# A change to a kernel

A Trainium2 kernel in raw Bass. Each change is traced through the code before it is run; then its result is given, and at the end why.

## The inputs

The reference program's inputs, by name, type and shape:

~~~text
x: float32 [32, 128, 256]
ctx_1024: float32 [32, 128, 256]
g_xattn: float32 [1]
g_ffn: float32 [1]
L0_xattn_Wi: float32 [256, 256]
L0_xattn_bi: float32 [256]
L0_xattn_Wg: float32 [256, 256]
L0_xattn_bg: float32 [256]
L0_xattn_A: float32 [256, 256]
L0_xattn_Bm: float32 [256, 256]
L0_xattn_Wo: float32 [256, 256]
L0_xattn_bo: float32 [256]
L0_xattn_decay: float32 [1, 16, 1]
L0_ffn_W1: float32 [1024, 256]
L0_ffn_b1: float32 [1024]
L0_ffn_W2: float32 [256, 1024]
L0_ffn_b2: float32 [256]
~~~

## The kernel

This version passes the check below. Parts that the changes do not touch are left out, as marked.

~~~python
import concourse.bass as bass
from concourse import mybir
from contextlib import ExitStack
def build(nc, x_in, x_rows_in, ctx_in, wsq_in, w1_in, w2_in, cols_in, rows_in, out):
    f32 = mybir.dt.float32
    f32r = mybir.dt.float32r
    f16 = mybir.dt.float16
    bf16 = mybir.dt.bfloat16
    i32 = mybir.dt.int32
    ALU = mybir.AluOpType
    ACT = mybir.ActivationFunctionType
    AX = mybir.AxisListType
    P = 128
    NC, _, TILES, D = x_in.shape
    K = D // P
    B = ctx_in.shape[3]
    T = ctx_in.shape[4]
    N = B * T
    F = w1_in.shape[2] // P
    PAIRS = F // 2
# ... lines 21 to 28 left out
    assert K == 2 and T * B * K <= 512 and TILES * P == N and F % 2 == 0 and NC % 2 == 0
    C_BI, C_BG, C_DECAY, C_B1 = 0, K, 2 * K, 3 * K
    C_GX, C_GF = 3 * K + F, 3 * K + F + 1
    NCOLS = 3 * K + F + 2
    WI, WG, BM, WA, WO = range(5)
    ctx = ExitStack()
    with ctx:
# ... lines 36 to 39 left out
        wsq = [sb(f"wsq{n}", [P, K, D]) for n in range(5)]
        wi_hi, wi_lo = sb("wi_hi", [P, K, D], f32r), sb("wi_lo", [P, K, D], f32r)
        wg_hi, wg_lo = sb("wg_hi", [P, K, D], f32r), sb("wg_lo", [P, K, D], f32r)
        bm_hi, bm_lo = sb("bm_hi", [P, K, D], f32r), sb("bm_lo", [P, K, D], f32r)
        aw_hi, aw_lo = sb("aw_hi", [P, K, D], f32r), sb("aw_lo", [P, K, D], f32r)
        a_hi, a_lo = sb("a_hi", [P, K, D], f16), sb("a_lo", [P, K, D], f16)
        wo_hi, wo_lo = sb("wo_hi", [P, K, D], f16), sb("wo_lo", [P, K, D], f16)
        w1_raw, w2_raw = sb("w1_raw", [P, K, F * P]), sb("w2_raw", [P, F, D])
        w1_q, w2_q = sb("w1_q", [P, K, F * P], bf16), sb("w2_q", [P, F, D], bf16)
        w_abs, unused = sb("w_abs", [P, 4, F * D // 2]), sb("unused", [P, 1])
        w_round = sb("w_round", [P, 2 * F * D])
        whole_up, whole_down = sb("whole_up", [P, 1]), sb("whole_down", [P, 1])
        cols = sb("cols", [P, NCOLS])
        rows = sb("rows", [P, 2, D])
        bo_g, b2_g = sb("bo_g", [P, D]), sb("b2_g", [P, D])
        b1_s = sb("b1_s", [P, F])
# ... lines 56 to 59 left out
        tops = sb("tops", [P, 3])
# ... lines 61 to 69 left out
        S_A, S_CH, I_CH, S_WO, S_X, S_H = (sc[:, n:n + 1] for n in range(6))
        gates = sb("gates", [P, 2])
        gate_sc = sb("gate_sc", [P, 2])
        gsum = sb("gsum", [P, 4])
# ... lines 74 to 80 left out
        keep = sb("keep", [P, K, B, T + 1])
# ... lines 82 to 90 left out
        inp_hi, inp_lo = sb("inp_hi", [P, K, N], f32r), sb("inp_lo", [P, K, N], f32r)
# ... lines 92 to 105 left out
        h_hi, h_lo = sb("h_hi", [P, F, N], f16), sb("h_lo", [P, F, N], f16)
        y = sb("y", [P, 2, TILES, D])
        end_hi, end_lo = sb("end_hi", [P, F, N], f16), sb("end_lo", [P, F, N], f16)
# ... lines 109 to 111 left out
        ret_ps, inp_ps = bank("ret_ps"), bank("inp_ps")
        hid_ps = [bank("hid_ps0"), bank("hid_ps1")]
        y_ps, att_ps = bank("y_ps"), bank("att_ps")
        cols_in_s, rows_in_s = sem("cols_in_s"), sem("rows_in_s")
        wsq_in_s = [sem(f"wsq_in{n}") for n in range(5)]
# ... lines 117 to 124 left out
        dve_prep = sem("dve_prep")
        act_prep = sem("act_prep")
        pool_prep = sem("pool_prep")
# ... lines 128 to 133 left out
        inp_sum, inp_set, inp_hi_set, inp_lo_set = sem("inp_sum"), sem("inp_set"), sem("inp_hi_set"), sem("inp_lo_set")
        gate_sum, gate_set = sem("gate_sum"), sem("gate_set")
# ... lines 136 to 164 left out
        def split(q):
            return upto(q) - 1
# ... lines 167 to 184 left out
        CHUNK, NEXT_CHUNK, THIRD, FOURTH = (0, 0), (0, 1), (0, 2), (0, 3)
        HIDDEN_SLOTS = (0, 1, 2, 4)
        LAST, NEXT = (0, NC - 1), (0, NC - 2)
        PAR = (NC - 1) % 2
        END_ATT, END_T, END_Y = (ret_ps, att_ps), (inp_ps, pre_ps[1 - PAR]), (inp_ps, ret_ps)
        FIRST_T, FIRST_INP = (ret_ps, att_ps), (inp_ps, hid_ps[0])
        FIRST_GATE, FIRST_PRE = (ret_ps, att_ps), (pre_ps[0], y_ps)
        HALF = T // TILES
        def rows_of(t):
            return slice(t * P, (t + 1) * P)
        def quarter(w, n):
            size = F * D // QUARTERS
            return w[:, :, :].rearrange("p k n -> p (k n)")[:, n * size:(n + 1) * size]
        def round_of(n):
            size = F * D // QUARTERS
            return w_round[:, n * size:(n + 1) * size]
        def step_cols(j):
            return slice(j * B, (j + 1) * B)
        QUARTERS = 4
# ... lines 204 to 210 stand in the diff
        WHOLES = [n for at in WHOLE_AT.values() for n in at]
        adone = {name: n + 1 for n, name in enumerate(APREP)}
        block = ctx.enter_context(nc.Block())
        @block.sync
        def _(sp):
            def load_norm(q):
                if exists(plus(q, -2)):
                    sp.wait_ge(xh1_set, upto(plus(q, -2)))
                    sp.wait_ge(squared, upto(plus(q, -2)))
                sp.dma_start(x_norm[:, q[1] % 2, :, :], x_rows_in[number(q)]).then_inc(x_norm_in[q[1] % 2], 16)
                sp.dma_start(cx[:, q[1] % 2, :, :, :], ctx_in[number(q)]).then_inc(cx_in[q[1] % 2], 16)
            sp.dma_start(x_norm[:, 0, 0, :], x_in[0][:, 0, :]).then_inc(early_x, 16)
            sp.dma_start(cx[:, 0, :, :, :], ctx_in[0]).then_inc(cx_in[0], 16)
            sp.dma_start(x_norm[:, 0, 1, :], x_in[0][:, 1, :]).then_inc(x_norm_in[0], 16)
            for n in (WA, WG, BM):
                sp.dma_start(wsq[n][:, :, :], wsq_in[n]).then_inc(wsq_in_s[n], 16)
# ... lines 227 to 234 left out
            def body(c):
                norm, project, chain, attend, ffn = stages(c)
# ... lines 237 to 254 left out
        def _(pool):
# ... lines 256 to 280 left out
            def whole_low(name, high, part, weight):
                pool.wait_ge(act_prep, adone[name])
                nc.gpsimd.tensor_tensor(part[:, :, :], wsq[weight][:, :, :], high[:, :, :].bitcast(f32),
                                        ALU.subtract).then_inc(pool_prep, 1)
# ... lines 285 to 294 left out
            whole_low("wi", wi_hi, wi_lo, WI)
            whole_low("wg", wg_hi, wg_lo, WG)
            pool.wait_ge(dve_prep, done["inv"])
            nc.gpsimd.tensor_scalar(S_WO, inv[:, 1:2], WEIGHT_TOP, None, ALU.mult)
            nc.gpsimd.tensor_scalar(S_X, inv[:, 2:3], HIDDEN_TOP / HIDDEN_SCALE, None, ALU.mult)
            nc.gpsimd.tensor_scalar(S_H, inv[:, 2:3], HIDDEN_TOP, None, ALU.mult).then_inc(pool_prep, 1)
            def body(c):
                norm, project, chain, attend, ffn = stages(c)
# ... lines 303 to 322 left out
                if chain and peeled != NC - 1:
                    if isinstance(c[0], int) and c[1] == 0:
                        pool.wait_ge(act_prep, adone["bo_b2"])
# ... lines 326 to 339 left out
        def _(act):
            act.dma_start(cols[:, :], cols_in).then_inc(cols_in_s, 16)
            act.dma_start(wsq[WI][:, :, :], wsq_in[WI]).then_inc(wsq_in_s[WI], 16)
            act.dma_start(wsq[WO][:, :, :], wsq_in[WO]).then_inc(wsq_in_s[WO], 16)
            act.wait_ge(const_set, 4)
            nc.scalar.activation(unused[:, :], ones[:, 0:1], ACT.Sigmoid)
            act.wait_ge(cols_in_s, 16)
            nc.scalar.activation(gates[:, :], cols[:, C_GX:C_GX + 2], ACT.Tanh).then_inc(act_prep, 1)
            def carry(q):
                act.wait_ge(r_set, upto(q))
                nc.scalar.copy(cx2[:, :, :, 0], r[:, :, :, T]).then_inc(r_carried, 1)
            def square(q):
                act.wait_ge(cx_in[q[1] % 2], landed(q))
                if exists(plus(q, -1)):
                    act.wait_ge(r_set, upto(plus(q, -1)))
                nc.scalar.activation(cx2[:, :, :, 1:T + 1], cx[:, q[1] % 2, :, :, :], ACT.Square).then_inc(squared, 1)
            act.wait_ge(dve_prep, done["zero"])
            for k in range(K):
                last = nc.scalar.activation(keep[:, k, :, 1:T + 1], keep[:, k, :, 1:T + 1], ACT.Identity,
# ... lines 359 to 364 stand in the diff
                                            accum_out=tops[:, n:n + 1])
            last.then_inc(act_prep, 1)
            def ret_high(q):
                act.wait_ge(ret_set, upto(q))
                nc.scalar.copy(ret_hi[:, :, :], ret[:, :, :]).then_inc(ret_hi_set, 1)
            def inp_out(q):
                act.wait_ge(inp_sum, upto(q))
                for m in range(K):
                    last = nc.scalar.activation(inp[:, m, :].rearrange("p (t b) -> p b t", t=T),
# ... lines 374 to 379 stand in the diff
                act.wait_ge(gate_sum, upto(q))
                for m in range(K):
                    last = nc.scalar.activation(gate[:, q[1] % 2, m, :], ret_ps[:, m * N:(m + 1) * N], ACT.Sigmoid,
                                                bias=cols[:, C_BG + m:C_BG + m + 1])
                last.then_inc(gate_set, 1)
            def first_inp(t):
                act.wait_ge((early_inp_sum, inp_sum)[t], 1)
                for m in range(K):
                    last = nc.scalar.activation(inp_first[:, m, rows_of(t)], FIRST_INP[t][:, m * P:(m + 1) * P], ACT.Identity,
                                                bias=cols[:, C_BI + m:C_BI + m + 1])
                last.then_inc((early_inp, inp_set)[t], 1)
            def first_scaled(t):
                act.wait_ge((early_inp_sum, inp_sum)[t], 1)
                act.wait_ge(dve_prep, done["bi_s"])
                for m in range(K):
                    last = nc.scalar.activation(inp_scaled[:, m, rows_of(t)], FIRST_INP[t][:, m * P:(m + 1) * P],
                                                ACT.Identity, bias=bi_s[:, m:m + 1], scale=S_CH)
                last.then_inc(early_scaled, 1)
            def first_gate(t):
                act.wait_ge((early_gate_sum, gate_sum)[t], 1)
                for m in range(K):
                    last = nc.scalar.activation(gate[:, 0, m, rows_of(t)], FIRST_GATE[t][:, m * P:(m + 1) * P],
                                                ACT.Sigmoid, bias=cols[:, C_BG + m:C_BG + m + 1])
                last.then_inc((early_gate, gate_set)[t], 1)
            def first_tanh(j):
                act.wait_ge(step_sum, j + 1)
                act.wait_ge(dve_prep, done["s_a"])
                sums = FIRST_PRE[j // HALF][:, 0:K * P].rearrange("p (k n) -> p k n", k=K)
                nc.scalar.activation(state[:, 0, :, step_cols(j)], sums[:, :, step_cols(j % HALF)],
                                     ACT.Tanh, scale=I_CH).then_inc(state_set, 1)
            def rest_high(q):
                act.wait_ge(rest_set, upto(q))
                nc.scalar.copy(rest_hi[:, :, :], rest[:, :, :]).then_inc(rest_hi_set, 1)
            def norm_apply(q):
                act.wait_ge(shifted1, upto(q) - (1 if q is NEXT_CHUNK else 2))
                act.wait_ge(xh1_t, upto(plus(q, -1)))
                act.wait_ge(x_norm_in[q[1] % 2], landed(q))
                for t in range(TILES):
                    last = nc.scalar.activation(xh1[:, t, :], x_norm[:, q[1] % 2, t, :], ACT.Identity,
                                                bias=shift1[:, t:t + 1], scale=rs1[:, t:t + 1])
                last.then_inc(xh1_set, 1)
# ... lines 421 to 436 left out
            def hidden_high(q, p):
                act.wait_ge(hid_set, upto(q, PAIRS, p + 1))
                nc.scalar.copy(h_hi[:, 2 * p:2 * p + 2, :], hid[:, p % 2, :, :]).then_inc(h_hi_set, 1)
# ... lines 440 to 444 left out
            def half_sum(n):
                w = (w1_raw[:, :, :].rearrange("p k n -> p (k n)") if n < 2 else
                     w2_raw[:, :, :].rearrange("p f n -> p (f n)"))
                act.wait_ge(w1_in_s[n] if n < 2 else w2_in_s, 16)
                size = F * D // 2
                return nc.scalar.activation(w_abs[:, n, :], w[:, n % 2 * size:(n % 2 + 1) * size], ACT.Abs,
                                            accum_out=gsum[:, n:n + 1])
            def scaled_high(high, weight, by):
                act.wait_ge(wsq_in_s[weight], 16)
                nc.scalar.mul(high[:, :, :], wsq[weight][:, :, :], by).then_inc(act_prep, 1)
            def whole(n):
                w, piece = n // QUARTERS, n % QUARTERS
                act.wait_ge(dve_prep, done["thr"])
                nc.scalar.activation(round_of(n), quarter((w1_raw, w2_raw)[w], piece), ACT.Identity,
                                     bias=whole_up[:, :], scale=per_mean[:, w:w + 1]).then_inc(rounded, 1)
            def ternary(n):
                w, piece = n // QUARTERS, n % QUARTERS
                act.wait_ge(rounded, WHOLES.index(n) + 1)
                nc.scalar.activation(quarter((w1_q, w2_q)[w], piece), round_of(n), ACT.Sign,
# ... lines 464 to 479 stand in the diff
            def end_normed_high(t):
                act.wait_ge(end_t, t + 1)
                nc.scalar.mul(xt_hi[:, PAR, :, rows_of(t)], END_T[t][:, 0:K * P].rearrange("p (k n) -> p k n", k=K),
                              S_X).then_inc(end_xt_hi, 1)
            def end_hidden(t, h):
                act.wait_ge(end_hid_sum, 2 * t + h + 1)
                if t == 0:
                    act.wait_ge(h_lo_set, upto(NEXT, PAIRS, PAIRS - 1 + h))
                else:
                    act.wait_ge(end_h_lo, h + 1)
                whole = hid[:, h, :, :].rearrange("p u n -> p (u n)")
                for u in range(4):
                    last = nc.scalar.activation(whole[:, u * P:(u + 1) * P], hid_ps[h][:, u * P:(u + 1) * P], ACT.Relu,
                                                bias=b1_s[:, 4 * h + u:4 * h + u + 1], scale=HIDDEN_SCALE)
                last.then_inc(end_hid, 1)
                act.wait_ge(end_hid, 2 * t + h + 1)
# ... lines 496 to 520 stand in the diff
                nc.scalar.mul(b2_g[:, :], rows[:, 1, :], gates[:, 1:2])
                nc.scalar.mul(bo_g[:, :], rows[:, 0, :], gates[:, 0:1]).then_inc(act_prep, 1)
                act.wait_ge(pool_prep, pdone["sc"])
                scaled_high(wo_hi, WO, S_WO)
            def prepare(j):
                for n in WHOLE_AT.get((1, j), ()):
                    whole(n)
                for n in SIGN_AT.get((1, j), ()):
                    ternary(n)
            def second():
                state_high(CHUNK)
                tanh_step(NEXT_CHUNK, 0)
                ret_high(THIRD)
                half_sum(1)
                tanh_step(NEXT_CHUNK, 1)
                half_sum(2)
                half_sum(3).then_inc(act_prep, 1)
# ... lines 538 to 543 stand in the diff
                tanh_step(NEXT_CHUNK, 4)
                gate_out(THIRD)
                prepare(4)
                tanh_step(NEXT_CHUNK, 5)
                rest_high(THIRD)
                carry(THIRD)
                square(FOURTH)
                prepare(5)
                tanh_step(NEXT_CHUNK, 6)
                normed_high(CHUNK)
                norm_apply(FOURTH)
                prepare(6)
                tanh_step(NEXT_CHUNK, 7)
                prepare(7)
            def body(c):
                norm, project, chain, attend, ffn = stages(c)
                peeled = c[1] if isinstance(c[0], int) else None
                if attend:
                    state_high(attend)
                for j in range(T):
                    if chain:
                        tanh_step(chain, j)
                    if j == 1 and project:
                        ret_high(project)
                    if j in HIDDEN_SLOTS and ffn:
                        hidden(ffn, HIDDEN_SLOTS.index(j))
                        hidden_high(ffn, HIDDEN_SLOTS.index(j))
                    if j == T // TILES and peeled == NC - 1:
# ... lines 572 to 577 stand in the diff
                        if norm:
                            carry(project)
                            square(norm)
                    if j == 6:
                        if project:
                            rest_high(project)
                        if attend:
                            normed_high(attend)
                        if norm:
                            norm_apply(norm)
                    for n in WHOLE_AT.get((peeled, j), ()):
                        whole(n)
                    for n in SIGN_AT.get((peeled, j), ()):
                        ternary(n)
            run(body, first, second)
            end_state_high(1)
            for p in (0, 1):
# ... lines 595 to 606 left out
        def _(dve):
            def prep(name, ins):
                ins.then_inc(dve_prep, 1)
                dve.wait_ge(dve_prep, done[name])
# ... lines 611 to 620 left out
            def norm_apply(q):
                dve.wait_ge(rstd1, upto(q))
                if exists(plus(q, -1)):
                    dve.wait_ge(xh1_t, upto(plus(q, -1)))
                for t in range(TILES):
                    last = nc.vector.tensor_scalar(xh1[:, t, :], x_norm[:, q[1] % 2, t, :], mv1[:, t, 0:1],
                                                   rs1[:, t:t + 1], ALU.subtract, ALU.mult)
                last.then_inc(xh1_set, 1)
            def scan(q):
                dve.wait_ge(squared, upto(q))
                if exists(plus(q, -1)):
                    dve.wait_ge(r_carried, upto(plus(q, -1)))
                nc.vector.tensor_tensor_scan(r[:, :, :, :].rearrange("p k b t -> p (k b t)"),
                                             keep[:, :, :, :].rearrange("p k b t -> p (k b t)"),
                                             cx2[:, :, :, :].rearrange("p k b t -> p (k b t)"),
                                             0.0, ALU.mult, ALU.add).then_inc(r_set, 1)
            def retain(q):
                dve.wait_ge(xh1_t, upto(q))
                dve.wait_ge(r_set, upto(q))
                nc.vector.tensor_tensor(ret[:, :, :].rearrange("p k (b t) -> p k b t", t=T),
                                        ret_ps[:, :].rearrange("p (k b t) -> p k b t", k=K, t=T),
                                        r[:, :, :, 1:T + 1], ALU.mult).then_inc(ret_set, 1)
            def ret_low(q):
                dve.wait_ge(ret_hi_set, split(q))
                nc.vector.tensor_tensor(ret_lo[:, :, :], ret[:, :, :], ret_hi[:, :, :].bitcast(f32),
                                        ALU.subtract).then_inc(ret_lo_set, 1)
            def inp_low(q):
                dve.wait_ge(inp_hi_set, split(q))
                nc.vector.tensor_tensor(inp_lo[:, :, :], inp[:, :, :], inp_hi[:, :, :].bitcast(f32),
                                        ALU.subtract).then_inc(inp_lo_set, 1)
# ... lines 651 to 655 left out
            def rest_low(q):
                dve.wait_ge(rest_hi_set, split(q))
# ... lines 658 to 761 left out
            def scaled_low(name, high, part, weight, by):
                dve.wait_ge(act_prep, adone[name])
                high = high[:, :, :] if high.dtype == f16 else high[:, :, :].bitcast(f32)
                prep(f"{name}_lo", nc.vector.scalar_tensor_tensor(out=part[:, :, :], in0=wsq[weight][:, :, :],
                                                                  scalar=by, in1=high, op0=ALU.mult,
                                                                  op1=ALU.subtract))
            def scan_half(k):
                return nc.vector.tensor_tensor_scan(r[:, k, :, :].rearrange("p b t -> p (b t)"),
                                                    keep[:, k, :, :].rearrange("p b t -> p (b t)"),
# ... lines 771 to 778 left out
                dve.wait_ge((early_rstd, rstd1)[t], 1)
                nc.vector.tensor_scalar(xh1[:, t, :], x_norm[:, 0, t, :], mv1[:, t, 0:1], rs1[:, t:t + 1],
                                        ALU.subtract, ALU.mult).then_inc((early_xh, xh1_set)[t], 1)
            def first_retain(t):
                dve.wait_ge((early_t, xh1_t)[t], 1)
                dve.wait_ge(r_set, 1)
                now = r[:, :, :, 1 + t * HALF:1 + (t + 1) * HALF].rearrange("p k b t -> p k t b")
                nc.vector.tensor_tensor(ret_first[:, :, rows_of(t)].rearrange("p k (t b) -> p k t b", b=B),
                                        FIRST_T[t][:, 0:K * P].rearrange("p (k t b) -> p k t b", k=K, b=B),
                                        now, ALU.mult).then_inc((early_ret, ret_set)[t], 1)
            def first_rest(t):
                dve.wait_ge((early_gate, gate_set)[t], 1)
                dve.wait_ge(early_scaled, t + 1)
                nc.vector.scalar_tensor_tensor(out=rest_first[:, :, rows_of(t)], in0=gate[:, 0, :, rows_of(t)], scalar=1.0,
                                               in1=inp_scaled[:, :, rows_of(t)], op0=ALU.subtract, op1=ALU.mult,
                                               reverse0=True).then_inc((early_rest, rest_set)[t], 1)
# ... lines 795 to 800 stand in the diff
            first_apply(0)
# ... lines 802 to 810 stand in the diff
            prep("top", nc.vector.tensor_scalar(pow2[:, :].bitcast(i32), top[:, :].bitcast(i32), 0x7F800000, None,
                                                ALU.bitwise_and))
            prep("inv", nc.vector.reciprocal(inv[:, :], pow2[:, :]))
            first_retain(1)
            prep("s_ch", nc.vector.tensor_scalar(S_CH, inv[:, 0:1], WEIGHT_TOP * STATE_SCALE, None, ALU.mult))
            nc.vector.tensor_scalar(bi_s[:, :], cols[:, C_BI:C_BI + K], S_CH, None, ALU.mult).then_inc(dve_prep, 1)
            nc.vector.tensor_scalar(I_CH, pow2[:, 0:1], 1.0 / (WEIGHT_TOP * STATE_SCALE), None, ALU.mult)
            nc.vector.tensor_scalar(S_A, inv[:, 0:1], WEIGHT_TOP, None, ALU.mult).then_inc(dve_prep, 1)
            dve.wait_ge(x_norm_in[1], landed(NEXT_CHUNK))
            nc.vector.bn_stats(st1[:, 0, :], x_norm[:, 1, 0, :])
            nc.vector.bn_stats(st1[:, 1, :], x_norm[:, 1, 1, :]).then_inc(stats1, 1)
# ... lines 822 to 829 stand in the diff
                                        ALU.mult, ALU.mult)
                nc.vector.tensor_scalar(gate_sc[:, 1:2], pow2[:, 2:3], 1.0 / HIDDEN_TOP, gates[:, 1:2], ALU.mult, ALU.mult)
                prep("gates_out", nc.vector.tensor_scalar(b1_s[:, :], cols[:, C_B1:C_B1 + F], S_H, None, ALU.mult))
            def sums_of_partition():
                dve.wait_ge(act_prep, adone["sums"])
                prep("gpart", nc.vector.tensor_reduce(gpart[:, :], gsum[:, :].rearrange("p (w h) -> p w h", w=2),
                                                                  AX.X, ALU.add))
            def threshold():
                dve.wait_ge(pe_prep, 2)
                prep("gmean", nc.vector.tensor_scalar(thr[:, :], hid_ps[1][:, 0:2], 1.0 / (F * P * D), Q_EPS,
                                                      ALU.mult, ALU.add))
# ... lines 841 to 850 stand in the diff
                inp_low(NEXT_CHUNK)
                gated_state(CHUNK, 5)
# ... lines 853 to 861 stand in the diff
                scaled_low("wo", wo_hi, wo_lo, WO, S_WO)
            def second():
                gated_state(NEXT_CHUNK, 0)
                state_low(CHUNK)
                gated_state(NEXT_CHUNK, 1)
                retain(THIRD)
                gated_state(NEXT_CHUNK, 2)
                ret_low(THIRD)
                gated_state(NEXT_CHUNK, 3)
                sums_of_partition()
                threshold()
                gates_of_columns()
                residual(CHUNK)
                gated_state(NEXT_CHUNK, 4)
                inp_low(THIRD)
                x1_stats(CHUNK)
# ... lines 878 to 882 left out
                rest_all(THIRD)
                x1_apply(CHUNK)
                gated_state(NEXT_CHUNK, 7)
                rest_low(THIRD)
                normed_low(CHUNK)
                scan(FOURTH)
            def body(c):
                norm, project, chain, attend, ffn = stages(c)
                peeled = c[1] if isinstance(c[0], int) else None
                for j in range(T):
# ... lines 893 to 901 left out
                    if j == 1:
                        if project:
                            retain(project)
# ... lines 905 to 908 left out
                    if j == 2:
                        if project:
                            ret_low(project)
# ... lines 912 to 922 left out
                    if j == 4:
                        if project:
                            inp_low(project)
# ... lines 926 to 932 left out
                    if j == 6:
                        if project:
                            rest_all(project)
                        if norm:
                            scan(norm)
                    if j == 7:
                        if project:
                            rest_low(project)
# ... lines 941 to 968 left out
        def _(pe):
# ... lines 970 to 979 left out
            def normed_t(q):
                pe.wait_ge(xh1_set, upto(q))
                for t in range(TILES):
                    for k in range(K):
                        last = nc.tensor.transpose(ret_ps[:, k * N + t * P:k * N + (t + 1) * P],
                                                   xh1[:, t, k * P:(k + 1) * P], ident[:, :])
                last.then_inc(xh1_t, 1)
            def high_terms(ps, w_hi, w_lo, v_hi, start=True):
                for m in range(K):
                    cut = slice(m * P, (m + 1) * P)
                    for k in range(K):
                        for w in (w_hi, w_lo):
                            nc.tensor.matmul(ps[:, m * N:(m + 1) * N], w[:, k, cut], v_hi[:, k, :],
                                             start=start and m == 0 and k == 0 and w is w_hi, stop=False,
                                             skip_group_check=True)
            def low_terms(ps, w_hi, v_lo, stop=True):
                for m in range(K):
                    cut = slice(m * P, (m + 1) * P)
                    for k in range(K):
                        last = nc.tensor.matmul(ps[:, m * N:(m + 1) * N], w_hi[:, k, cut], v_lo[:, k, :],
                                                start=False, stop=stop and k == K - 1, skip_group_check=True)
                return last
            def inp_product(q):
                if q is NEXT_CHUNK:
                    pe.wait_ge(pool_prep, pdone["wi_lo"])
                pe.wait_ge(ret_hi_set, split(q))
                high_terms(inp_ps, wi_hi, wi_lo, ret_hi)
                pe.wait_ge(ret_lo_set, split(q))
                low_terms(inp_ps, wi_hi, ret_lo).then_inc(inp_sum, 1)
            def gate_product(q):
                if q is NEXT_CHUNK:
                    pe.wait_ge(pool_prep, pdone["wg_lo"])
                pe.wait_ge(inp_hi_set, split(q))
                high_terms(ret_ps, wg_hi, wg_lo, inp_hi)
                pe.wait_ge(inp_lo_set, split(q))
                low_terms(ret_ps, wg_hi, inp_lo).then_inc(gate_sum, 1)
            def from_inp(q, m):
                if m == 0 and q is NEXT_CHUNK:
                    pe.wait_ge(dve_prep, done["bm_lo"])
                if m == 0 and exists(plus(q, -2)):
                    pe.wait_ge(state_set, upto(plus(q, -2), T))
                parts(lambda m: pre_ps[q[1] % 2][:, m * N:(m + 1) * N], bm_hi, bm_lo, inp_hi, inp_lo,
                      start=True, stop=False, blocks=(m,))
            def from_rest(q):
                if q is NEXT_CHUNK:
                    pe.wait_ge(dve_prep, done["aw_lo"])
                pe.wait_ge(rest_hi_set, split(q))
                high_terms(pre_ps[q[1] % 2], aw_hi, aw_lo, rest_hi, start=False)
                pe.wait_ge(rest_lo_set, split(q))
                return low_terms(pre_ps[q[1] % 2], aw_hi, rest_lo, stop=False)
            def step(q, j):
                pe.wait_ge(m_hi_set, fed(q, j))
                for m in range(K):
                    for k in range(K):
                        for w in (a_hi, a_lo):
# ... lines 1035 to 1038 left out
                for m in range(K):
                    for k in range(K):
                        last = nc.tensor.matmul(pre_ps[q[1] % 2][:, m * N + j * B:m * N + (j + 1) * B],
                                                a_hi[:, k, m * P:(m + 1) * P], m_lo[:, k, :],
# ... lines 1043 to 1076 left out
            def y_product(q, f):
# ... lines 1078 to 1082 left out
                for t in range(TILES):
                    for h in (h_hi, h_lo):
                        last = nc.tensor.matmul(y_ps[:, t * D:(t + 1) * D], h[:, f, t * P:(t + 1) * P], w2_q[:, f, :],
                                                start=f == 0 and t == 0 and h is h_hi,
                                                stop=f == F - 1 and h is h_lo, skip_group_check=True)
                if f == F - 1:
# ... lines 1089 to 1116 left out
            def end_y_product(t, h):
# ... lines 1118 to 1120 left out
                for f in range(4 * h, 4 * h + 4):
                    for part in (end_hi, end_lo):
                        last = nc.tensor.matmul(END_Y[t][:, 0:D], part[:, f, rows_of(t)], w2_q[:, f, :],
                                                start=f == 0 and part is end_hi, stop=f == F - 1 and part is end_lo)
# ... lines 1125 to 1129 left out
            def whole(bank, weight, moving, t, start=True, stop=True):
                for m in range(K):
                    for k in range(K):
                        last = nc.tensor.matmul(bank[:, m * P:(m + 1) * P], wsq[weight][:, k, m * P:(m + 1) * P],
# ... lines 1134 to 1136 left out
            def first_t(t):
                pe.wait_ge((early_xh, xh1_set)[t], 1)
                for k in range(K):
                    last = nc.tensor.transpose(FIRST_T[t][:, k * P:(k + 1) * P], xh1[:, t, k * P:(k + 1) * P], ident[:, :])
                last.then_inc((early_t, xh1_t)[t], 1)
            def first_inp(t):
                pe.wait_ge(wsq_in_s[WI], 16)
                pe.wait_ge((early_ret, ret_set)[t], 1)
                whole(FIRST_INP[t], WI, ret_first, t).then_inc((early_inp_sum, inp_sum)[t], 1)
            def first_gate(t):
                pe.wait_ge(wsq_in_s[WG], 16)
                pe.wait_ge((early_inp, inp_set)[t], 1)
                whole(FIRST_GATE[t], WG, inp_first, t).then_inc((early_gate_sum, gate_sum)[t], 1)
            def first_from_inp(t):
                pe.wait_ge(wsq_in_s[BM], 16)
                pe.wait_ge(early_scaled, t + 1)
                whole(FIRST_PRE[t], BM, inp_scaled, t, stop=False)
            def first_from_rest(t):
                pe.wait_ge(wsq_in_s[WA], 16)
                pe.wait_ge((early_rest, rest_set)[t], 1)
                return whole(FIRST_PRE[t], WA, rest_first, t, start=False, stop=False)
            def first_step(j):
                bank, at = FIRST_PRE[j // HALF], j % HALF * B
                pe.wait_ge(m_hi_set, fed(CHUNK, j))
                for m in range(K):
                    for k in range(K):
                        for w in (a_hi, a_lo):
                            nc.tensor.matmul(bank[:, m * P + at:m * P + at + B], w[:, k, m * P:(m + 1) * P], m_hi[:, k, :],
                                             start=False, stop=False, skip_group_check=True)
                pe.wait_ge(m_lo_set, fed(CHUNK, j))
                for m in range(K):
                    for k in range(K):
                        last = nc.tensor.matmul(bank[:, m * P + at:m * P + at + B], a_hi[:, k, m * P:(m + 1) * P],
                                                m_lo[:, k, :], start=False, stop=k == K - 1, skip_group_check=True)
                last.then_inc(step_sum, 1)
            pe.wait_ge(idle_set, 1)
# ... lines 1173 to 1190 stand in the diff
                first_step(2)
                pe.wait_ge(pool_prep, pdone["wi_lo"])
                pe.wait_ge(ret_hi_set, split(NEXT_CHUNK))
                high_terms(inp_ps, wi_hi, wi_lo, ret_hi)
                pe.wait_ge(ret_lo_set, split(NEXT_CHUNK))
                low_terms(inp_ps, wi_hi, ret_lo).then_inc(inp_sum, 1)
# ... lines 1197 to 1206 stand in the diff
            def second():
                step(NEXT_CHUNK, 0)
                normed_t(THIRD)
                pe.wait_ge(dve_prep, done["wo_lo"])
                step(NEXT_CHUNK, 1)
                output_product(CHUNK, 0)
                output_product(CHUNK, 1)
                step(NEXT_CHUNK, 2)
                inp_product(THIRD)
                pe.wait_ge(dve_prep, done["gpart"])
                nc.tensor.matmul(hid_ps[1][:, 0:2], ones[:, :], gpart[:, :], start=True, stop=True).then_inc(pe_prep, 1)
                step(NEXT_CHUNK, 3)
                step(NEXT_CHUNK, 4)
                gate_product(THIRD)
                step(NEXT_CHUNK, 5)
                from_inp(THIRD, 0)
                from_inp(THIRD, 1)
# ... lines 1224 to 1226 left out
                from_rest(THIRD)
            def body(c):
                norm, project, chain, attend, ffn = stages(c)
                peeled = c[1] if isinstance(c[0], int) else None
                for j in range(T):
                    if chain:
                        step(chain, j)
                    if ffn and j < PAIRS:
                        if peeled == 2 and j in (0, 2):
                            pe.wait_ge(act_prep, adone[f"ternary{(2, 3)[j // 2]}"])
                        hidden_product(ffn, j)
                    if j == 0 and project:
                        normed_t(project)
                    if j < TILES and attend:
                        output_product(attend, j)
                    if j == 2 and project:
                        inp_product(project)
                    if j == 4 and ffn:
                        if peeled == 2:
                            pe.wait_ge(act_prep, adone[f"ternary{QUARTERS + 1}"])
                        y_product(ffn, 2)
                        y_product(ffn, 3)
                    if j == 4 and project:
                        gate_product(project)
                    if ffn:
                        for f in {3: (0, 1), 5: (4, 5), 6: (6, 7)}.get(j, ()):
                            if peeled == 2 and f % 2 == 0:
                                pe.wait_ge(act_prep, adone[f"ternary{QUARTERS + f // 2}"])
# ... lines 1255 to 1259 left out
                    if project:
                        if j == 6:
                            from_inp(project, 0)
                            from_inp(project, 1)
                        if j == 7:
                            from_rest(project)
# ... lines 1266 to 1279 left out
            for f in range(4, F):
# ... lines 1281 to 1287 left out
def kernel(x, ctx_1024, g_xattn, g_ffn, L0_xattn_Wi, L0_xattn_bi, L0_xattn_Wg, L0_xattn_bg, L0_xattn_A,
# ... lines 1289 to 1292 left out
    P, T = 128, 8
    x, ctx = np.asarray(x), np.asarray(ctx_1024)
    B, S, D = x.shape
# ... lines 1296 to 1303 left out
    gates = np.broadcast_to(np.concatenate([np.asarray(g_xattn), np.asarray(g_ffn)])[None, :], (P, 2))
    arrays = {
# ... lines 1306 to 1311 left out
        "cols_in": np.concatenate([column(L0_xattn_bi), column(L0_xattn_bg), column(decay), column(L0_ffn_b1), gates],
# ... lines 1313 to 1322 left out
~~~

## The check

Each version is built for the chip and then run in the instruction-level simulator with its race detector on. The run must end, and the outputs must be finite and agree with the reference within bounds. A version can fail by a data race, a semaphore race, a deadlock, NaN or inf, wrong values, a read of memory that it has not written, or a refusal by the build. The simulator fills memory that was never written with NaN and refuses most reads of bytes that still belong to an earlier tile. The race detector takes semaphore waits and drains, with what follows from them, as order. Queue order serves between TensorE's matmuls and transposes, except in the row-tile case below; on another engine it does not order a compute instruction's write after an earlier compute instruction's read, whatever the distance. It also counts as data races, when nothing orders them, two engines on one PSUM bank and 32-partition quadrant, reads included; two matmuls from different row tiles of one tiling mode into one bank and quadrant; and two Pool instructions in which different Q7 cores both read or both write the same 16 partitions, the cores being counted from each operand's start partition. A wait on an engine's compute instruction covers its earlier compute instructions. Most reads of SBUF or PSUM bytes last written under another tensor's name are refused, padding included.

## Change 1, to the kernel above

~~~diff
--- before.py
+++ after.py
@@ -204,7 +204,7 @@
         PREP = ["zero", "b1_top", "bound", "top", "inv", "s_ch", "bi_s", "s_a", "a_lo", "bm_lo", "aw_lo",
                 "wo_lo", "gpart", "gmean", "thr", "gates_out"]
         done = {name: n + 1 for n, name in enumerate(PREP)}
-        APREP = ["gates", "keep", "tops", "wi", "wg", "a", "bm", "aw", "bo_b2", "wo", "sums"]
+        APREP = ["gates", "keep", "wi", "tops", "wg", "a", "bm", "aw", "bo_b2", "wo", "sums"]
         PPREP = ["wi_lo", "wg_lo", "sc"]
         pdone = {name: n + 1 for n, name in enumerate(PPREP)}
         APREP += [f"ternary{n}" for at in SIGN_AT.values() for n in at]
@@ -359,6 +359,8 @@
                                             bias=cols[:, C_DECAY + k:C_DECAY + k + 1])
             last.then_inc(act_prep, 1)
             square((0, 0))
+            act.wait_ge(wsq_in_s[WI], 16)
+            nc.scalar.copy(wi_hi[:, :, :], wsq[WI][:, :, :]).then_inc(act_prep, 1)
             for n, weight in enumerate((WA, WO)):
                 act.wait_ge(wsq_in_s[weight], 16)
                 last = nc.scalar.activation(w_abs[:, n, 0:K * D], wsq[weight][:, :, :].rearrange("p k n -> p (k n)"), ACT.Abs,
@@ -374,6 +376,7 @@
                                                 inp_ps[:, m * N:(m + 1) * N].rearrange("p (b t) -> p b t", t=T), ACT.Identity,
                                                 bias=cols[:, C_BI + m:C_BI + m + 1])
                 last.then_inc(inp_set, 1)
+            def inp_high(q):
                 act.wait_ge(inp_set, upto(q))
                 nc.scalar.copy(inp_hi[:, :, :], inp[:, :, :]).then_inc(inp_hi_set, 1)
             def gate_out(q):
@@ -464,16 +467,15 @@
                                      bias=whole_down[:, :]).then_inc(act_prep, 1)
             carry(CHUNK)
             square(NEXT_CHUNK)
+            act.wait_ge(wsq_in_s[WG], 16)
+            nc.scalar.copy(wg_hi[:, :, :], wsq[WG][:, :, :]).then_inc(act_prep, 1)
             first_inp(0)
             first_scaled(0)
-            first_inp(1)
-            act.wait_ge(wsq_in_s[WI], 16)
-            nc.scalar.copy(wi_hi[:, :, :], wsq[WI][:, :, :]).then_inc(act_prep, 1)
-            first_gate(0)
-            act.wait_ge(wsq_in_s[WG], 16)
-            nc.scalar.copy(wg_hi[:, :, :], wsq[WG][:, :, :]).then_inc(act_prep, 1)
             act.wait_ge(dve_prep, done["s_a"])
             scaled_high(a_hi, WA, S_A)
+            first_gate(0)
+            norm_apply(NEXT_CHUNK)
+            first_inp(1)
             def end_state_high(t):
                 act.wait_ge(state_set, upto(LAST, T, (t + 1) * (T // TILES)))
                 nc.scalar.mul(s_hi[:, :, rows_of(t)], state[:, PAR, :, rows_of(t)], OUT_SCALE).then_inc(end_s_hi, 1)
@@ -496,25 +498,24 @@
                 nc.scalar.copy(end_hi[:, 4 * h:4 * h + 4, rows_of(t)],
                                whole.rearrange("p (u n) -> p u n", u=4)).then_inc(end_h_hi, 1)
             def first():
-                norm_apply(NEXT_CHUNK)
                 first_tanh(0)
                 first_scaled(1)
+                ret_high(NEXT_CHUNK)
+                first_tanh(1)
                 first_gate(1)
-                first_tanh(1)
-                ret_high(NEXT_CHUNK)
                 first_tanh(2)
                 scaled_high(bm_hi, BM, S_CH)
+                inp_out(NEXT_CHUNK)
                 first_tanh(3)
-                inp_out(NEXT_CHUNK)
+                inp_high(NEXT_CHUNK)
+                scaled_high(aw_hi, WA, S_CH)
                 first_tanh(4)
-                scaled_high(aw_hi, WA, S_CH)
                 carry(NEXT_CHUNK)
                 square(THIRD)
                 first_tanh(5)
                 gate_out(NEXT_CHUNK)
                 first_tanh(6)
                 rest_high(NEXT_CHUNK)
-                half_sum(0)
                 first_tanh(7)
                 act.wait_ge(act_prep, adone["gates"])
                 act.wait_ge(rows_in_s, 16)
@@ -538,6 +539,7 @@
                 prepare(1)
                 tanh_step(NEXT_CHUNK, 2)
                 inp_out(THIRD)
+                inp_high(THIRD)
                 prepare(2)
                 tanh_step(NEXT_CHUNK, 3)
                 prepare(3)
@@ -572,6 +574,7 @@
                         end_state_high(0)
                     if j == 3 and project:
                         inp_out(project)
+                        inp_high(project)
                     if j == 5:
                         if project:
                             gate_out(project)
@@ -795,6 +798,9 @@
             nc.vector.memset(keep[:, :, :, :], 0.0).then_inc(dve_prep, 1)
             first_stats(0)
             first_stats(1)
+            dve.wait_ge(cols_in_s, 16)
+            nc.vector.tensor_reduce(tops[:, 2:3], cols[:, C_B1:C_B1 + F], AX.X, ALU.max,
+                                    apply_absolute_value=True).then_inc(dve_prep, 1)
             dve.wait_ge(squared, 1)
             dve.wait_ge(act_prep, adone["keep"])
             scan_half(0)
@@ -802,9 +808,6 @@
             scan_half(1).then_inc(r_set, 1)
             first_retain(0)
             first_apply(1)
-            dve.wait_ge(cols_in_s, 16)
-            nc.vector.tensor_reduce(tops[:, 2:3], cols[:, C_B1:C_B1 + F], AX.X, ALU.max,
-                                    apply_absolute_value=True).then_inc(dve_prep, 1)
             dve.wait_ge(pe_prep, 1)
             nc.vector.tensor_scalar(top[:, 0:2], y_ps[:, 0:2], 2.0 ** -60, None, ALU.max)
             prep("bound", nc.vector.tensor_scalar(top[:, 2:3], y_ps[:, 2:3], HIDDEN_BOUND, None, ALU.add))
@@ -822,8 +825,9 @@
             dve.wait_ge(stats1, upto(NEXT_CHUNK))
             norm_mean(NEXT_CHUNK)
             scan(NEXT_CHUNK)
+            scaled_low("a", a_hi, a_lo, WA, S_A)
             first_rest(0)
-            scaled_low("a", a_hi, a_lo, WA, S_A)
+            retain(NEXT_CHUNK)
             def gates_of_columns():
                 dve.wait_ge(act_prep, adone["gates"])
                 nc.vector.tensor_scalar(gate_sc[:, 0:1], pow2[:, 1:2], 1.0 / (WEIGHT_TOP * OUT_SCALE), gates[:, 0:1],
@@ -841,10 +845,9 @@
                 prep("thr", nc.vector.reciprocal(per_mean[:, :], thr[:, :]))
             def first():
                 gated_state(CHUNK, 1)
-                retain(NEXT_CHUNK)
+                ret_low(NEXT_CHUNK)
                 gated_state(CHUNK, 2)
                 first_rest(1)
-                ret_low(NEXT_CHUNK)
                 gated_state(CHUNK, 3)
                 scaled_low("bm", bm_hi, bm_lo, BM, S_CH)
                 gated_state(CHUNK, 4)
@@ -853,9 +856,9 @@
                 scaled_low("aw", aw_hi, aw_lo, WA, S_CH)
                 gated_state(CHUNK, 6)
                 rest_all(NEXT_CHUNK)
-                scan(THIRD)
                 gated_state(CHUNK, 7)
                 rest_low(NEXT_CHUNK)
+                scan(THIRD)
                 norm_stats(THIRD)
                 norm_mean(THIRD)
                 norm_apply(THIRD)
@@ -1173,18 +1176,18 @@
             keep_warm(30)
             pe.wait_ge(const_set, 5)
             first_t(0)
-            first_t(1)
-            first_inp(0)
             pe.wait_ge(act_prep, adone["tops"])
             pe.wait_ge(dve_prep, done["b1_top"])
             nc.tensor.matmul(y_ps[:, 0:3], ones[:, :], tops[:, :], start=True, stop=True).then_inc(pe_prep, 1)
-            first_inp(1)
+            first_inp(0)
+            first_t(1)
             first_gate(0)
             first_from_inp(0)
-            first_gate(1)
+            first_inp(1)
+            normed_t(NEXT_CHUNK)
             first_from_rest(0).then_inc(step_sum, 1)
             def first():
-                normed_t(NEXT_CHUNK)
+                first_gate(1)
                 pe.wait_ge(dve_prep, done["a_lo"])
                 first_step(1)
                 first_from_inp(1)
@@ -1197,10 +1200,14 @@
                 first_step(3)
                 first_from_rest(1)
                 first_step(4)
+                pe.wait_ge(pool_prep, pdone["wg_lo"])
+                pe.wait_ge(inp_hi_set, split(NEXT_CHUNK))
+                high_terms(ret_ps, wg_hi, wg_lo, inp_hi)
                 first_step(5)
-                gate_product(NEXT_CHUNK)
+                pe.wait_ge(inp_lo_set, split(NEXT_CHUNK))
+                low_terms(ret_ps, wg_hi, inp_lo).then_inc(gate_sum, 1)
+                from_inp(NEXT_CHUNK, 0)
                 first_step(6)
-                from_inp(NEXT_CHUNK, 0)
                 from_inp(NEXT_CHUNK, 1)
                 first_step(7)
                 from_rest(NEXT_CHUNK)
~~~

### Trace

1. The hunks in order.
 - APREP: "wi" moves ahead of "tops".
 - ACT, after `square((0, 0))`: the `wi_hi` copy moves here from after `first_inp(1)`.
 - ACT: `inp_out` is cut in two, and its tail becomes `inp_high`.
 - ACT, before `first()`: `wg_hi`, `first_inp(0)`, `first_scaled(0)`, `a_hi`, `first_gate(0)`, `norm_apply(NEXT_CHUNK)`, `first_inp(1)`.
 - ACT `first()`: `ret_high`, `first_tanh`, `first_gate(1)`, `inp_out`, `inp_high`, `aw_hi` are reordered, and `half_sum(0)` is deleted.
 - ACT `second()` and body: `inp_high` follows `inp_out`.
 - DVE: the `b1_top` reduce into `tops[:, 2:3]` moves earlier.
 - DVE: `scaled_low("a")` goes before `first_rest(0)`, and `retain(NEXT_CHUNK)` moves out of `first()`.
 - DVE `first()`: `ret_low` moves earlier, `scan(THIRD)` later.
 - PE: the tops matmul, `first_t(1)`, `first_inp(1)`, `normed_t(NEXT_CHUNK)`, `first_gate(1)` are reordered. `gate_product(NEXT_CHUNK)` is split around `first_step(5)`, and `from_inp(NEXT_CHUNK, 0)` precedes `first_step(6)`.

2. Do the `act_prep` counts match the new issue order? The new list gives gates 1, keep 2, wi 3, tops 4, wg 5, a 6, bm 7, aw 8, bo_b2 9, wo 10, sums 11. ACT issues gates, the keep loop, `wi_hi`, the `accum_out` loop with its increment, `wg_hi`, `scaled_high(a_hi, ...)`, then bm and aw in `first()`. After `first_tanh(7)` come the `bo_g` increment and wo. The sums increment sits on `half_sum(3)`. Every number names its instruction.

3. Does moving `b1_top` break `dve_prep`? PREP still has zero 1 and b1_top 2, and the reduce is the second increment on DVE. Its `dve.wait_ge(cols_in_s, 16)` travels with it, and ACT issues that DMA first. ACT writes `tops` columns 0 and 1, DVE column 2, and the PE waits for both `adone["tops"]` and `done["b1_top"]`. This closes.

4. Can `normed_t(NEXT_CHUNK)` overwrite `ret_ps` while it is in use? `FIRST_GATE[0]` is `ret_ps`, read by ACT's `first_gate(0)`. `normed_t` waits `xh1_set` for NEXT_CHUNK, which needs the increment of ACT's `norm_apply(NEXT_CHUNK)`. That is issued after `first_gate(0)` on the same engine, so the wait covers the sigmoid reads. The earlier transpose in `ret_ps` was read by `first_retain(0)`, and `first_gate(0)` on the PE follows it through `early_ret`, `early_inp_sum` and `early_inp`. No bank conflict appears.

5. Is `xh1` safe under the earlier `norm_apply`? It waits `xh1_t` at the CHUNK count of 1, set by `first_t(1)`, after `first_t(0)` on the PE. Both tiles have then been read.

6. What of `att_ps`, `y_ps` and `inp_ps`? `first_gate(1)` writes `att_ps` after `inp_set` reaches 1. That follows `first_inp(1)`, which needed `ret_set` 1 from `first_retain(1)`, the reader of `att_ps`. `first_from_inp(1)` writes `y_ps` after `early_scaled` 2; `first_scaled` waits `done["bi_s"]`, later than DVE's two reads of `y_ps[:, 0:3]`. The NEXT_CHUNK product writes `inp_ps` after `ret_hi_set`, and `ret_high` follows `first_scaled(0)` on ACT. All ordered.

7. Can the new orders deadlock before `first()`? ACT `first_scaled(0)` needs `bi_s`. DVE reaches it after `first_retain(1)`, which needs the PE's `first_t(1)`, placed after `first_inp(0)`. `first_inp(0)` needs only `early_ret` and WI. The tops matmul needs ACT's early tops and `b1_top`, both now ahead. `retain(NEXT_CHUNK)` needs `normed_t`; that needs `norm_apply`, then `first_gate(0)` and `a_hi`, which need only `s_a` and `early_gate_sum`. `first_from_rest(0)` needs `first_rest(0)`, ahead of `retain` on DVE. No cycle.

8. Inside `first()`: `ret_high` waits for a `retain` issued before the step loop. `first_tanh(1)` waits for `first_step(1)`, which needs `a_lo` and the gated state. `first_rest(1)` needs ACT's `first_gate(1)`, placed after `first_tanh(1)`, while DVE places it after `gated_state(CHUNK, 2)`. The PE's `first_step(2)` precedes its inp product, whose `ret_lo_set` comes before `gated_state(CHUNK, 2)`. The split gate product waits `inp_hi_set` before `first_step(5)`; ACT's `inp_high` lies before `first_tanh(4)`. Its low half waits `inp_lo_set`, which DVE makes before `gated_state(CHUNK, 5)`. The intervening step writes another bank, so the open group in `ret_ps` keeps its bits. The PSUM page of the Trainium skill ties the clearing by a first matmul to the bank and quadrants written.

9. Does the later `scan(THIRD)` matter? `carry(NEXT_CHUNK)` and `square(THIRD)` on ACT wait on `r_set` of NEXT_CHUNK only. `retain(NEXT_CHUNK)` reads `r`; `ret_set` leads to `ret_high`, then `ret_low`'s wait on DVE, so the read has ended before `scan(THIRD)` writes. Ordered.

10. Who now writes what `half_sum(0)` wrote? The deleted call ran `w_abs[:, 0, :]` with `accum_out=gsum[:, 0:1]`. The remaining calls are in `second()`: `half_sum(1)`, `half_sum(2)`, `half_sum(3).then_inc(act_prep, 1)`, which write `gsum` columns 1, 2 and 3. No added line in the diff calls `half_sum(0)`, and no other printed line writes `gsum`.

11. Is column 0 read? `sums_of_partition` waits `adone["sums"]` = 11, still reached, then runs `tensor_reduce(gpart[:, :], gsum[:, :].rearrange("p (w h) -> p w h", w=2), AX.X, ALU.add)`. For w = 0 it adds columns 0 and 1. `gsum` is allocated `[P, 4]` and column 0 has no writer, so on every schedule the reduce takes in never-written SBUF, which holds NaN. Next, `gpart[:, 0]` would feed the ones matmul into `hid_ps[1][:, 0:2]`, then `thr`, `per_mean` and the rounding of `w1_raw`. No semaphore shows the loss, because the removed call carried no increment.

12. The reorderings hold in the printed lines; the deleted accumulation does not. The read of `gsum[:, 0:1]` is certain on every schedule and is met in `second()` before any output depends on it. The forecast is a failure on reading memory never written. If the simulator reports only its NaN contents, the same fault would appear as NaN on the way.

Verdict before the run: it reads memory that it has not written, or goes out of bounds (chance of passing: 4 in 100).

### Result

The version read memory that it had not written, or went out of bounds.

~~~text
RuntimeError: Attempt to read data for sbuf tensor gsum (id: 54) accessed memory that's partially uninitialized
~~~

## Trying a fix

Steps 10 and 11 found this fault. The refused tensor `gsum` is the one allocated `[P, 4]`, and "partially uninitialized" fits column 0, orphaned by the deleted `half_sum(0)`. A repair can supply that sum before `half_sum(3)` increments `act_prep`; its passing-version place in ACT `first()` does so.

~~~diff
--- before.py
+++ after.py
@@ -517,4 +517,5 @@
                 first_tanh(6)
                 rest_high(NEXT_CHUNK)
+                half_sum(0)
                 first_tanh(7)
                 act.wait_ge(act_prep, adone["gates"])
~~~

All four columns of `gsum` are written on ACT before the `sums` increment, which covers the earlier instructions. The restored call adds no increment, so `adone` stays right, and no new space is needed. Its wait on `w1_in_s[0]` stood at the same place before the change. The remaining risk is a hidden second fault in the reordered prologue, where left-out lines such as `gated_state` cannot be checked; the printed orders close. Chance of passing: 86 in 100.

The patched version passed the check.

The run confirms that restoring the call is enough for the check; the patched version was not run on a chip. The patch cures the fault: column 0 gets its sum and the wait on `w1_in_s[0]` returns. It gives up only the deletion, and the reorderings stay. Beside `half_sum(1)` in `second()`, ahead of `half_sum(3)`, is another place by the code, not run.

## Why change 1 failed

The rule comes from the check: a version can fail by a read of never-written memory, even when its wait is met. Before the change, `half_sum(0)` in ACT's `first()` protected the reduce. It also waited on `w1_in_s[0]`; without it the printed lines show no wait on `w1_in_s[0]` itself before `whole` reads the first half of `w1_raw` (not run).

A chip would be harmed, by the code: leftover bytes would enter the mean behind `thr` and `per_mean`.

The trace in hindsight. The forecast was right. Steps 10 and 11 decided it, and both hold.

Step 7 is false in "need only `s_a` and `early_gate_sum`": `scaled_high` also waits `wsq_in_s[weight]` at 16. Step 9 is false in "wait on `r_set` of NEXT_CHUNK only": `square` also waits `cx_in[q[1] % 2]`. Neither changes its finding. Step 11 notes that the removed call carried no increment but passes over its removed wait on `w1_in_s[0]`.

Steps 5 and 9 lean on `upto`, which is left out. The patched version, which differs from the failing one by one added line, shows that the reorderings pass the check; it settles nothing about the chip.

To carry over. When a reordering removes a call from one place, find where it is added back; if nowhere, list the bytes it wrote and the waits it made, since a later instruction's increment can still release the reader.
